# A change to a kernel

A Trainium2 kernel in raw Bass. Each change is traced through the code before it is run; then its result is given, and at the end why.

## The inputs

From the reference program:

~~~python
kernel_name = 'mk_conv_preact_d2_conv_nchw256_r2_dc9fe8'
~~~

The reference program's inputs, by name, type and shape:

~~~text
x: float32 [2, 128, 128, 128]
L0_conv_Wa: float32 [128, 128]
L0_conv_ba: float32 [128]
L0_conv_Wb: float32 [128, 128]
L0_conv_bb: float32 [128]
L0_conv_Wg: float32 [128, 128]
L0_conv_bg: float32 [128]
L0_conv_Wo: float32 [128, 128]
L0_conv_bo: float32 [128]
L1_conv_w_off: float32 [18, 128, 3, 3]
L1_conv_b_off: float32 [18]
L1_conv_w_def: float32 [128, 128, 3, 3]
~~~

## The kernel

This version passes the check below. Parts that the changes do not touch are left out, as marked.

~~~python
from contextlib import ExitStack
import concourse.bass as bass
from concourse import mybir
IMGS, CH, HH, WW = 2, 128, 128, 128
P = 128
GC = 4
GROUPS = IMGS * CH // GC
GPI = CH // GC
FG = GC * WW
TAPS, NOFF = 9, 18
REACH = 2
MARGIN = REACH + 1
BR, WC, UW = 8, 3, 64
RPI, SIDES = HH // BR, WW // UW
BPI = RPI * SIDES
BANDS = IMGS * BPI
WINDOWS = -(-UW // WC)
LASTC = UW - (WINDOWS - 1) * WC
SRC_R, SRC_C = BR + 2 * MARGIN, WC + 2 * MARGIN
NEAR_R = BR + 2 * REACH
WPIX = SRC_R * SRC_C
PADR = HH + 2 * MARGIN
ZC = (WINDOWS - 1) * WC + SRC_C
PADC = WW - UW + ZC
RB = 4
BLOCKS = -(-PADR // RB)
RING = 11
AHEAD = 3
BW = BR * UW
PAIRS = WINDOWS // 2
TGROUPS = -(-WINDOWS // 4)
BELOW_ALL = -1e30
EPS = 1e-5
TINY = 1e-30
ALU = mybir.AluOpType
ACT = mybir.ActivationFunctionType
AX = mybir.AxisListType
# ... lines 38 to 42 left out
CROWS = 4
Y_ROWS, X_ROWS = SRC_R * TAPS, SRC_C * TAPS
RAW_AT = 96
CONST_AT = RAW_AT + NOFF
SUM_ROWS = CONST_AT + 3
TROWS = 3
CHUNK = TROWS * BW
IN_OFF = 16 * 3
IN_SELECT, SELECT_STEPS = 16 * 9, 8
BAND_STEPS, ROW_STEPS = 12, 2 + 4 * TAPS
ABG_STEPS = 11
W_STEPS = 16
FINAL_STEPS = 14
KROWS = CONE + CROWS
AXIS_ROWS = 32
OWN = 3 * TAPS
PIXEL_SCALE, WEIGHT_TOP = 128.0, 8192.0
DEF, OFF = 0, 1
def wait(eng, sem, n):
    if isinstance(n, int) and n <= 0:
        return
    eng.wait_ge(sem, n)
def over(eng, first, last, end, step, body):
    for n in range(first):
        body(n, n % step)
    count = (end - first - last) // step * step
    with eng.Fori(0, count // step) as i:
        for u in range(step):
            body(i * step + (first + u), (first + u) % step)
    for n in range(first + count, end):
        body(n, n % step)
def preact_conv_kernel(nc, x, Wa, ba, Wb, bb, Wg, bg, Wo, bo, w_off, b_off, w_def,
                       ident_d, group_mask_d, select_d, select_all_d, coords_d, out):
    with ExitStack() as ctx:
        def sb(name, shape, dt=F32):
            return ctx.enter_context(nc.sbuf_tensor(name, shape, dt))
        def sem(name):
            return ctx.enter_context(nc.semaphore(name))
        x1_pad = nc.dram_tensor("x1_pad", [IMGS, CH, BLOCKS * RB, PADC], F32, kind="Internal").ap()
        hat_rows = [nc.dram_tensor("hat_y", [AHEAD, TROWS, SRC_R, CHUNK], F32, kind="Internal").ap(),
                    nc.dram_tensor("hat_x", [AHEAD, TROWS, SRC_C, CHUNK], F32, kind="Internal").ap()]
        pairs = [ctx.enter_context(nc.psum_tensor(f"pair{i}", [P, 2, 512], F32)) for i in range(2)]
        bank = [pairs[0][:, 0], pairs[0][:, 1], pairs[1][:, 0], pairs[1][:, 1]]
        bank += [ctx.enter_context(nc.psum_tensor(f"bank{i}", [P, 512], F32))[:]
                 for i in range(4, 8)]
        XR, BATCH = 8, 4
# ... lines 89 to 91 left out
        ones_row = sb("ones_row", [1, P])
        minus_half = sb("minus_half", [P, BATCH])
        minus_one = sb("minus_one", [P, 3])
        abg_space = sb("abg_space", [P, 6 * P])
        w_abg = abg_space[:, 0:3 * P].rearrange("p (j c) -> p j c", j=3)
# ... lines 97 to 104 left out
        all_b, all_o = sb("all_b", [P, P]), sb("all_o", [P, P])
        bias_off = sb("bias_off", [P, 1])
        w_hi, w_lo = (sb(n, [P, TAPS, P], F16) for n in ("w_hi", "w_lo"))
        woff = sb("woff", [P, TAPS, 2 * 32], F16)
        woff_hi, woff_lo = woff[:, :, 0:32], woff[:, :, 32:2 * 32]
        w_most = sb("w_most", [P, 2])
        w_top = sb("w_top", [1, 2])
        w_top_all, w_scale, unscale = (sb(n, [P, 2]) for n in ("w_top_all", "w_scale", "unscale"))
        select = sb("select", [SUM_ROWS, 2, P], F16)
        ramps = sb("ramps", [P, BW], BF16)
        BR2 = XR // BATCH
        XA = 6
# ... lines 117 to 128 left out
        xT_hi, xT_lo = (samples_lo[:].rearrange("p s k c -> p (s k c)")[:, i * FG:(i + 1) * FG]
                        for i in range(2))
        unused = samples_hi[:].rearrange("p s k c -> p (s k c)")[:, 0:16 * FG].bitcast(F32)
        x_bo = unused[:, 0:2 * FG].rearrange("p (s c) -> p s c", s=2)
        w_abg_work = unused[:, 7 * FG:7 * FG + 3 * P].rearrange("p (j c) -> p j c", j=3)
        xT, aT, gT, bm, gated = (unused[:, i * FG:(i + 1) * FG] for i in range(2, 7))
        hy_all, hx_all = (sb(n, [P, TAPS, BW]) for n in ("hy_all", "hx_all"))
        hy_flat, hx_flat = (t[:].rearrange("p k c -> p (k c)") for t in (hy_all, hx_all))
        x1g = (hy_flat[:, 0:BATCH * GC * PADC]
               .rearrange("p (s f w) -> p s f w", s=BATCH, f=GC))
        pad_rows = hx_flat[:, 0:MARGIN * PADC]
        s6 = sb("s6", [P, BATCH, 6])
        mv1 = sb("mv1", [P, BR2, BATCH, 2])
        mv2 = sb("mv2", [P, GROUPS, 2])
        mg2 = sb("mg2", [P, GROUPS, 2])
        devs = sb("devs", [P, GROUPS])
        devs2 = sb("devs2", [P, GROUPS])
        vare2 = sb("vare2", [P, GROUPS])
        picked = sb("picked", [P, 2, IMGS, GPI])
        stats_c = sb("stats_c", [P, 2, IMGS])
        norm_c = sb("norm_c", [P, 2, IMGS])
        norm_band = sb("norm_band", [P, 2, IMGS, BPI])
        raw = sb("raw", [P, RING * RB, PADC])
        far_raw = raw[:, 0:SRC_R, :].rearrange("p r w -> p (r w)")
        z_near = (abg_space[:, 0:(UW + 2) * (BR + 2)]
# ... lines 154 to 156 left out
        offs_hi, offs_lo = (sb(n, [SUM_ROWS, BW], F16) for n in ("offs_hi", "offs_lo"))
        farthest = sb("farthest", [P, BANDS])
        dist = sb("dist", [P, 2, BW])
        hats = sb("hats", [P, 2, BW])
# ... lines 161 to 164 left out
        select_all = (zT_flat[:, 2 * P:(2 + TAPS) * P].bitcast(BF16)
                      .rearrange("p (j c) -> p j c", j=NOFF))
        chosen = (zT_flat[:, (2 + TAPS) * P:(3 + TAPS) * P].bitcast(BF16)
                  .rearrange("p (h c) -> p h c", h=2))
        w_work = [weights[:, 0].rearrange("p k c -> p (k c)")[:, 0:TAPS * P],
# ... lines 170 to 183 left out
        band_row = sb("band_row", [P, 1])
        row_shift = sb("row_shift", [P, 1])
        middle = ramps[0:NOFF]
        parts = sb("parts", [P, BW], BF16)
        offs, rest = hy_all[0:NOFF, 0], hy_all[0:NOFF, 1]
        row_in, row_z, row_zT = (hy_all[:, 2, i * P:(i + 1) * P] for i in range(3))
        far_dist, far_hats, far_weights = hx_all[:, 0:2], hx_all[:, 2:4], weights[:, 1, 0]
        samples = weights[:, 0]
        in_f32 = sem("in_f32")
        in_off = sem("in_off")
        in_def = sem("in_def")
        const_set = sem("const_set")
        in_select = sem("in_select")
        select_set = sem("select_set")
        rows_spread = sem("rows_spread")
        rows_copied = sem("rows_copied")
        x_in = [sem(f"x_in{s}") for s in range(XR)]
        x1_out = [sem(f"x1_out{s}") for s in range(BATCH)]
        pad_set = sem("pad_set")
        pad_out = sem("pad_out")
        bn_done = sem("bn_done")
        mv_ready = sem("mv_ready")
        mean_summed = sem("mean_summed")
        mg_ready = sem("mg_ready")
        dev_ready = sem("dev_ready")
# ... lines 209 to 274 left out
        def after_wait(eng):
            eng.sem_inc(waits_taken, 1)
# ... lines 277 to 299 left out
        def batch_ahead(g, s):
            if s % BATCH != 2:
                return None
            if isinstance(g, int):
                c = g // BATCH + 1
                return (c, c % BR2) if c < GROUPS // BATCH else None
            return ((g - s) // BATCH + s // BATCH + 1, (s // BATCH + 1) % BR2)
        B_T, B_A, B_B, B_G, B_AB, B_O, B_ST, B_W = range(8)
        B_OFF, B_CONV, B_ZT, B_S = 0, 2, (3, 4), (5, 6, 7)
        def zT_copied(n, g):
            a = sum(1 for h in range(g + 1) if h % 2 == 0)
            v = g + 1 - a
            na = (TGROUPS + 1) // 2
            return n * na + a, n * (TGROUPS - na) + v
        def pairs_until(n, g):
            return PAIRS * n + min(2 * g + 2, PAIRS)
        def pair_before(n, p):
            return PAIRS * n + p - 3 if p > 2 else PAIRS * (n - 1) + (9, 10, 8)[p]
        def sampled_pair(b):
            return bank[B_S[b]][:, 0:TAPS * 2 * WC * BR].rearrange("p (k c) -> p k c", k=TAPS)
        ORDER = [(step[0], int(step[1:])) for step in (
            "h0 s0 s1 s2 k0 h1 c0 c1 T0 k1 s3 s4 z0 z1 O0 k2 s5 c2 c3 T1 k3 s6 P0 s7 c4 T2 k4 c5 s8 Q0 "
            "c6 k5 G0 T3 s9 k6 H0 c7 T4 k7 s10 c8 T5 k8 R0").split()]
        def hats_landed(n):
            return hat_out[n % AHEAD], 32 * (n // AHEAD + 1)
        def first_block(n):
            return n // BPI * BLOCKS + n % BPI // SIDES * (BR // RB)
        def last_unit(block):
            b = min(block % BLOCKS // (BR // RB), RPI - 1)
            return block // BLOCKS * BPI + b * SIDES + SIDES - 1
        def block_landed(block):
            return raw_in[block % RING], 16 * (block // RING + 1)
        def bands(eng, stages):
            ahead = {"c": -1, "s": 0, "k": 1, "T": 1, "z": 2, "h": 3, "O": 3, "P": 3, "Q": 3,
                     "G": 3, "H": 3, "R": 3}
            for n in range(-AHEAD, BANDS + 1):
                for kind, j in ORDER:
                    m = n + ahead[kind]
                    if kind in stages and 0 <= m < BANDS:
                        stages[kind](m, m % 2, j)
        block = ctx.enter_context(nc.Block())
        @block.sync
        def _(sp):
            def load_x(g, s):
                wait(sp, x_turned, g - XR + 1)
                wait(sp, xbo_ready, g - XR + 1)
                sp.dma_start(xg[:, s, :].rearrange("p (f w) -> p f w", f=GC),
                             x_groups[bass.ds(g, 1)].rearrange("g h f w -> (g h) f w")
                             ).then_inc(x_in[s], 16)
            for g in range(BATCH):
                load_x(g, g)
            for dst, src in ((w_abg[:, 0], Wa), (w_abg[:, 1], Wb), (w_abg[:, 2], Wg), (w_o[:], Wo),
                             (bias_a[:], ba.rearrange("(p a) -> p a", a=1)),
                             (bias_g[:], bg.rearrange("(p a) -> p a", a=1)),
                             (row_b[:], bb.rearrange("(a p) -> a p", a=1)),
                             (row_o[:], bo.rearrange("(a p) -> a p", a=1)),
                             (ident[:], ident_d), (group_mask[:], group_mask_d)):
                sp.dma_start(dst, src).then_inc(in_f32, 16)
            for g in range(BATCH, XR):
                load_x(g, g)
            sp.dma_start(w_offs, w_off).then_inc(in_off, 16)
            sp.wait_ge(const_set, 7)
            sp.dma_start(bias_off[0:NOFF, :],
                         b_off.rearrange("(p a) -> p a", a=1)).then_inc(in_off, 16)
            sp.dma_start(parts[CONE:KROWS, :], coords_d).then_inc(in_off, 16)
            sp.dma_start(w_defs, w_def).then_inc(in_def, 16)
            sp.dma_start(select_all, select_all_d).then_inc(in_def, 16)
            sp.wait_ge(select_set, 2)
            sp.dma_start(ramps[CONST_AT:SUM_ROWS, :], coords_d[0:3]).then_inc(in_select, 16)
            for axis, size in enumerate((SRC_R, SRC_C)):
                used = size * TAPS
                sp.dma_start(chosen[CONST_AT + 1 + axis:CONST_AT + 2 + axis, axis, 0:used],
                             coords_d[0:1, 0:used]).then_inc(in_select, 16)
                for g in range(TROWS):
                    at = g * TROWS * size
                    sp.dma_start(
                        chosen[CONST_AT:CONST_AT + 1, axis, at:at + TROWS * size]
                        .rearrange("p (o k) -> p o k", k=TROWS),
                        select_d[axis * AXIS_ROWS + OWN:axis * AXIS_ROWS + OWN + 1]
# ... lines 379 to 381 left out
                        allow_slow_non_contiguous=True).then_inc(in_select, 16)
            sp.wait_ge(pad_set, 1)
            for b in range(IMGS):
                for r in (0, PADR - MARGIN):
                    sp.dma_start(x1_pad[b, :, r:r + MARGIN, :].rearrange("c r w -> c (r w)"),
                                 pad_rows).then_inc(pad_out, 16)
                sp.dma_start(x1_pad[b, :, PADR:, :].rearrange("c r w -> c (r w)"),
                             pad_rows[:, 0:(BLOCKS * RB - PADR) * PADC]).then_inc(pad_out, 16)
            def store_x1(g, s):
                wait(sp, x1_ready, g + 1)
                sp.dma_start(x1_groups[bass.ds(g, 1), MARGIN:MARGIN + HH]
                             .rearrange("g r f w -> (g r) f w"),
                             x1g[:, s % BATCH]).then_inc(x1_out[s % BATCH], 16)
            def group(g, s):
                if isinstance(g, int) and g == 5:
                    sp.wait_ge(select_set, SELECT_STEPS - 1)
                    sp.dma_start(chosen[RAW_AT:RAW_AT + NOFF], chosen[0:NOFF]
                                 ).then_inc(in_select, 16)
                if not isinstance(g, int) or g + XR < GROUPS:
                    load_x(g + XR, s)
                if not isinstance(g, int) or g > 0:
                    store_x1(g - 1, (s - 1) % XR)
# ... lines 404 to 408 left out
            def load_block(block):
                if block >= IMGS * BLOCKS:
                    return
                if block >= RING:
                    sp.wait_ge(y_ready, last_unit(block - RING) + 1)
                slot = block % RING
                sp.dma_start(raw[:, slot * RB:(slot + 1) * RB, :].rearrange("p r w -> p (r w)"),
                             x1_pad[block // BLOCKS, :, block % BLOCKS * RB:(block % BLOCKS + 1) * RB, :]
                             .rearrange("c r w -> c (r w)")).then_inc(raw_in[slot], 16)
            def store_y(n):
                b = n // SIDES
                sp.wait_ge(y_ready, n + 1)
                sp.dma_start(out_v[b // RPI, :, b % RPI * BR * WW:(b % RPI + 1) * BR * WW],
                             y[:, b % 2, :]).then_inc(y_out[b % 2], 16)
            def spread_hats(n):
                sp.wait_ge(*hats_landed(n))
                for g in range(TROWS):
                    wait(sp, weights_ready, TAPS * (n - 1) + TROWS * (g + 1))
                    rows = [hat_rows[0][n % AHEAD, g, g:g + NEAR_R].rearrange("(r o) c -> r o c", o=1),
                            hat_rows[1][n % AHEAD, g].rearrange("(o r) c -> o r c", o=1)]
                    for dst, src in zip((hy_flat, hx_flat), rows):
                        sp.dma_start(dst[g * SRC_C:(g + NEAR_R) * SRC_C,
                                         g * CHUNK:(g + 1) * CHUNK],
                                     src.broadcast_to([NEAR_R, SRC_C, CHUNK])
                                     ).then_inc(hat_in[g], 16)
# ... lines 434 to 448 left out
            def reload_weights():
                sp.dma_start(w_defs, w_def).then_inc(g_w_in, 16)
                sp.dma_start(w_offs, w_off).then_inc(g_w_in, 16)
                sp.dma_start(select_all, select_all_d).then_inc(g_w_in, 16)
# ... lines 453 to 473 left out
        def _(pe):
            pe.wait_ge(const_set, 2)
            def spread_rows():
                pe.wait_ge(in_f32, 160)
                nc.tensor.matmul(bank[B_B][:, 0:P], ones_row[:], row_b[:], start=True, stop=True)
                nc.tensor.matmul(bank[B_B][:, P:2 * P], ones_row[:], row_o[:], start=True,
                                 stop=True).then_inc(rows_spread, 1)
            def mean_sum(c, s):
                wait(pe, mv_ready, BATCH * (c + 1))
                wait(pe, vare_ready, c)
                nc.tensor.matmul(bank[B_ST][:, 0:2 * BATCH], average[:],
                                 mv[:, s].rearrange("p g k -> p (g k)"), start=True,
                                 stop=True).then_inc(mean_summed, 1)
            def var_sum(c, s):
                wait(pe, dev2_ready, c + 1)
                nc.tensor.matmul(bank[B_ST][:, 2 * BATCH:3 * BATCH], average[:], dev2[:, s],
                                 start=True, stop=True).then_inc(var_summed, 1)
            def turn(g, s):
                wait(pe, xT_ready, g)
                if isinstance(g, int):
                    pe.wait_ge(x_in[s], 16 * (g // XR + 1))
                else:
                    pe.wait_ge(x_in[s], (g - s) * (16 // XR) + 16)
                for f in range(GC):
                    mm = nc.tensor.transpose(bank[B_T][:, f * P:(f + 1) * P],
                                             xg[:, s, f * WW:(f + 1) * WW], ident[:])
                mm.then_inc(x_turned, 1)
            def gate(g):
                wait(pe, gated_ready, g + 1)
                wait(pe, x1_ready, g)
                for f in range(GC):
                    mm = nc.tensor.matmul(bank[B_O][:, f * P:(f + 1) * P],
                                          gated[:, f * P:(f + 1) * P], w_o[:],
                                          start=True, stop=True)
                mm.then_inc(o_done, 1)
# ... lines 509 to 521 left out
            def group(g, s):
                known = isinstance(g, int)
                pe.wait_ge(xT_hi_ready, g + 1)
                wait(pe, aT_ready, g)
                wait(pe, gT_ready, g)
                for b, j in ((B_A, 0), (B_G, 2)):
                    nc.tensor.matmul(bank[b], w_abg_hi[:, j], xT_hi[:], start=True, stop=False)
                    nc.tensor.matmul(bank[b], w_abg_lo[:, j], xT_hi[:], start=False, stop=False)
                if not known or g + 1 < GROUPS:
                    turn(g + 1, (s + 1) % XR)
                pe.wait_ge(xT_lo_ready, g + 1)
                nc.tensor.matmul(bank[B_A], w_abg_hi[:, 0], xT_lo[:], start=False,
                                 stop=True).then_inc(a_done, 1)
                wait(pe, bm_ready, g)
                if known and g == 0:
                    pe.wait_ge(rows_copied, 1)
                for f in range(GC):
                    columns = slice(f * P, (f + 1) * P)
                    for i, (part, w) in enumerate(((xT_hi, w_abg_hi), (xT_hi, w_abg_lo),
                                                   (xT_lo, w_abg_hi))):
                        mm = nc.tensor.matmul(bank[B_B][:, columns], part[:, columns], w[:, 1],
                                              start=(i == 0), stop=(i == 2))
                mm.then_inc(b_done, 1)
                nc.tensor.matmul(bank[B_G], w_abg_hi[:, 2], xT_lo[:], start=False,
                                 stop=True).then_inc(g_done, 1)
                ahead = batch_ahead(g, s)
                if ahead:
                    mean_sum(*ahead)
                if not known or g > 0:
                    gate(g - 1)
                if ahead:
                    var_sum(*ahead)
                pe.wait_ge(aT_ready, g + 1)
                pe.wait_ge(bm_ready, g + 1)
                wait(pe, gated_ready, g)
                for f in range(GC):
                    mm = nc.tensor.matmul(bank[B_AB][:, f * P:(f + 1) * P],
                                          bm[:, f * P:(f + 1) * P], aT[:, f * P:(f + 1) * P],
                                          start=True, stop=True)
                mm.then_inc(ab_done, 1)
                if known and g == 4:
                    pe.wait_ge(scaling, 4)
                    for j in (DEF, OFF):
                        mm = nc.tensor.transpose(bank[B_W][0:1, j * P:(j + 1) * P],
                                                 w_most[:, j:j + 1], ident[:])
                    mm.then_inc(scaling, 1)
                elif known and g == 6:
                    pe.wait_ge(scaling, 6)
                    nc.tensor.matmul(bank[B_W][:, 0:2], ones_row[:], w_top[:], start=True,
                                     stop=True).then_inc(scaling, 1)
# ... lines 572 to 580 left out
            def conv(n, u, k):
                if k == 0:
                    wait(pe, lows_ready, PAIRS * (n + 1))
                    wait(pe, y_ready, n)
                for w_part, part in ((w_hi, samples_hi), (w_lo, samples_hi), (w_hi, samples_lo)):
                    mm = nc.tensor.matmul(bank[B_CONV], w_part[:, k, :], part[:, u, k, :],
                                          start=(k == 0 and (w_part, part) == (w_hi, samples_hi)),
                                          stop=(k == TAPS - 1 and part is samples_lo))
                if k == TAPS - 1:
                    mm.then_inc(conv_done, 1)
            def locate(n, u, _):
                pe.wait_ge(off_split, n + 1)
                wait(pe, dist_ready, n)
                for axis in range(2):
                    nc.tensor.matmul(pairs[0][:, axis, :], select[:, axis, :],
                                     offs_hi[:], start=True, stop=False)
                    mm = nc.tensor.matmul(pairs[0][:, axis, :], select[0:CONST_AT, axis, :],
                                          offs_lo[0:CONST_AT, :], start=False, stop=True)
                mm.then_inc(located, 1)
# ... lines 600 to 645 left out
            def convolve_offset_parts(n):
                products = [(z_hi, k, 2 * 32, k % 2 * 64) for k in range(TAPS)]
                products += [(z_lo, k, 32, (64, 0, 96, 32)[k % 4]) for k in range(TAPS)]
                for i, (pixels, k, width, at) in enumerate(products):
                    if i == TAPS:
                        pe.wait_ge(z_lo_ready, n + 1)
                    ky, kx = k // 3, k % 3
                    mm = nc.tensor.matmul(
                        bank[B_OFF][at:at + width, :].rearrange("p (w r) -> p w r", r=BR),
                        woff[:, k, 0:width], pixels[:, kx:kx + UW, ky:ky + BR],
                        start=(i < 2), stop=(i + 4 >= len(products)), tile_position=(0, at))
                return mm
            def offsets(n, u, _):
                pe.wait_ge(z_hi_ready, n + 1)
                wait(pe, dist_ready, n)
                convolve_offset_parts(n).then_inc(off_done, 1)
            pe.wait_ge(select_set, SELECT_STEPS)
            pe.wait_ge(scaling, W_STEPS)
            bands(pe, {"c": conv, "Q": locate, "s": sample, "T": turn_windows, "O": offsets})
            pe.wait_ge(far_step, 1)
            nc.tensor.transpose(bank[B_OFF][0:BANDS, 0:P], farthest[:],
                                ident[:]).then_inc(far_step, 1)
            pe.wait_ge(far_step, 3)
            nc.tensor.transpose(bank[B_OFF][0:1, 0:BANDS], far_band[:],
                                ident[0:BANDS, 0:BANDS]).then_inc(far_step, 1)
            def far_band_products(img, b, side, n):
# ... lines 672 to 676 left out
                with pe.Fori(0, HH) as h:
# ... lines 678 to 681 left out
                    for k in range(TAPS):
                        for d in range(2):
                            mm = nc.tensor.matmul(pairs[0][:, d, :],
                                                  select_all[0:KROWS, 2 * k + d, :],
                                                  parts[0:KROWS, :], start=True, stop=True)
                        mm.then_inc(g_coord_done, 1)
                        if k == 0:
# ... lines 689 to 692 left out
                pe.wait_ge(g_added, (n + 1) * HH * TAPS)
                for k in range(TAPS):
                    mm = nc.tensor.matmul(bank[B_CONV], w_defs[:, k, :], samples[:, k, :],
                                          start=(k == 0), stop=(k == TAPS - 1))
                mm.then_inc(g_conv_done, 1)
                pe.wait_ge(g_conv_done, n + 1)
                after_wait(pe)
            general(pe, far_band_products,
                    ((g_off_done, 1), (g_row_turned, HH), (g_coord_done, HH * TAPS),
                     (g_sampled, HH * TAPS), (g_conv_done, 1)))
        @block.scalar
        def _(act):
            act.wait_ge(in_f32, 160)
            def norm_x(g, s):
                wait(act, x_turned, g + 1)
                if isinstance(g, int):
                    act.wait_ge(nb_ready, g // BATCH + 1)
                else:
                    act.wait_ge(nb_ready, (g - s) // BATCH + s // BATCH + 1)
                wait(act, xT_lo_ready, g)
                nc.scalar.activation(xT[:], bank[B_T], ACT.Identity,
                                     bias=nbias[:, s // BATCH, s % BATCH:s % BATCH + 1],
                                     scale=rstd[:, s // BATCH, s % BATCH:s % BATCH + 1]
                                     ).then_inc(xT_ready, 1)
            def high_x(g):
                wait(act, xT_ready, g + 1)
                wait(act, g_done, g)
                nc.scalar.copy(xT_hi[:], xT[:]).then_inc(xT_hi_ready, 1)
            norm_x(0, 0)
            high_x(0)
            def group(g, s):
                ahead = not isinstance(g, int) or g + 1 < GROUPS
                if ahead:
                    norm_x(g + 1, (s + 1) % XR)
                act.wait_ge(a_done, g + 1)
                wait(act, ab_done, g)
                nc.scalar.activation(aT[:], bank[B_A], ACT.Identity, bias=bias_a[:],
                                     scale=abg_unscale[:, 0:1]).then_inc(aT_ready, 1)
                if ahead:
                    high_x(g + 1)
                act.wait_ge(g_done, g + 1)
                wait(act, gated_ready, g)
                nc.scalar.activation(gT[:], bank[B_G], ACT.Sigmoid, bias=bias_g[:],
                                     scale=abg_unscale[:, 2:3]).then_inc(gT_ready, 1)
# ... lines 737 to 781 left out
            def evict_offsets(n, u, _):
                act.wait_ge(off_done, n + 1)
                wait(act, off_split, n)
                nc.scalar.activation(offs4[0:CONST_AT, :], bank[B_OFF][0:CONST_AT, :], ACT.Identity,
                                     bias=bias_off[0:CONST_AT, :],
                                     scale=unscale[0:CONST_AT, OFF:OFF + 1]
                                     ).then_inc(off_evicted, 1)
            def distances(n, u, _):
                act.wait_ge(located, n + 1)
                wait(act, hats_ready, n)
                wait(act, reached, n)
                nc.scalar.activation(dist[:], pairs[0][:], ACT.Abs).then_inc(dist_ready, 1)
            def store_hats(n, u, _):
                wait(act, hats_ready, n + 1)
                for axis, rows in enumerate((Y_ROWS, X_ROWS)):
                    act.dma_start(hat_rows[axis][n % AHEAD].rearrange("g r (k c) -> (g r k) c", k=TROWS),
                                  hats[0:rows, axis, :]).then_inc(hat_out[n % AHEAD], 16)
            def copy_samples(n, u, p):
                b = p % 3
                wait(act, sampled, PAIRS * n + p + 1)
                if p == 0:
                    wait(act, conv_done, n - 1)
                c0, c1 = 2 * p * WC * BR, min(2 * (p + 1) * WC * BR, BW)
                nc.scalar.activation(samples_hi[:, u, :, c0:c1], sampled_pair(b)[:, :, 0:c1 - c0],
                                     ACT.Copy).then_inc(samples_ready, 1)
            def copy_windows(n, u, g):
                if g % 2:
                    return
                wait(act, z_turned, TGROUPS * n + g + 1)
                wait(act, sampled, pairs_until(n - 1, g))
                c = min(4, WINDOWS - 4 * g)
                nc.scalar.copy(zT[0:WPIX, 4 * g:4 * g + c, :].rearrange("p w c -> p (w c)"),
                               bank[B_ZT[0]][0:WPIX, 0:c * P]).then_inc(zT_a, 1)
            act.wait_ge(select_set, SELECT_STEPS)
            act.wait_ge(scaling, W_STEPS)
            act.wait_ge(final, FINAL_STEPS)
# ... lines 818 to 820 left out
        def _(dve):
            nc.vector.memset(average[:], 1.0 / P).then_inc(const_set, 1)
            nc.vector.memset(ones_row[:], 1.0).then_inc(const_set, 1)
            nc.vector.memset(minus_half[:], -0.5).then_inc(const_set, 1)
            def row_stats(g, s):
                if isinstance(g, int):
                    dve.wait_ge(x_in[s], 16 * (g // XR + 1))
                else:
                    dve.wait_ge(x_in[s], (g - s) * (16 // XR) + 16)
                nc.vector.bn_stats(st6[:, s, :], xg[:, s, :]).then_inc(bn_done, 1)
            def row_means(g, s):
                nc.vector.bn_aggr(mv[:, s // BATCH, s % BATCH, :], st6[:, s, :]).then_inc(mv_ready, 1)
            def deviations(c, s):
                dve.wait_ge(mean_summed, c + 1)
                nc.vector.tensor_copy(mg[:, s].rearrange("p g k -> p (g k)"),
                                      bank[B_ST][:, 0:2 * BATCH]).then_inc(mg_ready, 1)
                dve.wait_ge(mg_ready, c + 1)
                nc.vector.tensor_tensor(dev[:, s], mv[:, s, :, 0], mg[:, s, :, 0],
                                        ALU.subtract).then_inc(dev_ready, 1)
                dve.wait_ge(dev_ready, c + 1)
                nc.vector.tensor_tensor(dev2[:, s], dev[:, s], dev[:, s],
                                        ALU.mult).then_inc(dev2_ready, 1)
            def variance(c, s):
                dve.wait_ge(var_summed, c + 1)
                nc.vector.scalar_tensor_tensor(
                    out=spread[:, s], in0=bank[B_ST][:, 2 * BATCH:3 * BATCH], scalar=EPS,
                    in1=mg[:, s, :, 1], op0=ALU.add, op1=ALU.add).then_inc(spread_ready, 1)
                dve.wait_ge(spread_ready, c + 1)
                nc.vector.tensor_scalar(vare[:, s], spread[:, s], PIXEL_SCALE ** -2, None,
                                        ALU.mult).then_inc(vare_ready, 1)
            def norm_bias(c, s):
                dve.wait_ge(rstd_ready, c + 1)
                nc.vector.scalar_tensor_tensor(
                    out=nbias[:, s], in0=mg[:, s, :, 0], scalar=-1.0,
                    in1=rstd[:, s], op0=ALU.mult, op1=ALU.mult).then_inc(nb_ready, 1)
            def add_x(g, s):
# ... lines 857 to 861 left out
                else:
                    dve.wait_ge(x1_out[r], (g - r) * (16 // BATCH))
                h = x1g[:, r, :, MARGIN:MARGIN + WW]
                nc.vector.tensor_tensor(
                    h, bank[B_O].rearrange("p (f w) -> p f w", f=GC),
                    x_bo[:, s % 2, :].rearrange("p (f w) -> p f w", f=GC),
                    ALU.add).then_inc(x1_ready, 1)
                dve.wait_ge(x1_ready, g + 1)
                nc.vector.bn_stats(s6[:, r, :], h).then_inc(bn2_done, 1)
            def x1_means(g, s):
                nc.vector.bn_aggr(mv1[:, s // BATCH, s % BATCH, :],
                                  s6[:, s % BATCH, :]).then_inc(mv1_ready, 1)
            def keep_x1_means(g, s):
                dve.wait_ge(mv1_ready, g + 1)
                nc.vector.tensor_copy(
                    mv2[:, bass.ds(g - (BATCH - 1), BATCH), :].rearrange("p g k -> p (g k)"),
                    mv1[:, s // BATCH].rearrange("p g k -> p (g k)")).then_inc(mv2_ready, BATCH)
            def scale_abg():
                dve.wait_ge(in_f32, 160)
                nc.vector.scalar_tensor_tensor(out=w_abg_work[:], in0=w_abg[:], scalar=-1.0,
                                               in1=w_abg[:], op0=ALU.mult,
                                               op1=ALU.max).then_inc(abg, 1)
                dve.wait_ge(abg, 1)
                nc.vector.tensor_reduce(abg_most[:], w_abg_work[:], AX.X,
                                        ALU.max).then_inc(abg, 1)
                dve.wait_ge(abg, 3)
                nc.vector.tensor_reduce(
                    abg_top[:], bank[B_W][0:1, 0:3 * P].rearrange("p (j c) -> p j c", j=3),
                    AX.X, ALU.max).then_inc(abg, 1)
                dve.wait_ge(abg, 5)
                nc.vector.tensor_scalar(abg_top_all[:], bank[B_W][:, 0:3], TINY, None,
                                        ALU.max).then_inc(abg, 1)
                dve.wait_ge(abg, 7)
                nc.vector.tensor_scalar(abg_unscale[:], abg_top_all[:],
                                        1 / (PIXEL_SCALE * WEIGHT_TOP), None, ALU.mult)
                for j in range(3):
                    ins = nc.vector.tensor_scalar(w_abg_work[:, j], w_abg[:, j],
                                                  abg_scale[:, j:j + 1], WEIGHT_TOP, ALU.mult,
                                                  ALU.mult)
                ins.then_inc(abg, 2)
                dve.wait_ge(abg, 9)
                nc.vector.tensor_copy(w_abg_hi[:], w_abg_work[:]).then_inc(abg, 1)
                dve.wait_ge(abg, 10)
                nc.vector.tensor_tensor(w_abg_lo[:], w_abg_work[:], w_abg_hi[:],
                                        ALU.subtract).then_inc(abg, 1)
            def scale_weights(g):
# ... lines 908 to 919 left out
                elif g == 4:
                    dve.wait_ge(select_set, 2)
                    for axis, size in enumerate((SRC_R, SRC_C)):
                        for t in range(TROWS):
                            at = t * TROWS * size
                            ins = nc.vector.tensor_copy(
                                chosen[0:RAW_AT, axis, at:at + TROWS * size]
                                .rearrange("p (o k) -> p o k", k=TROWS),
                                select_all[0:RAW_AT, :, 0:size]
                                .rearrange("p (g k d) o -> p g d o k", g=TROWS, d=2)[:, t, axis])
                        ins.then_inc(select_set, 1)
                    for q in range(0, RAW_AT, 32):
                        nc.vector.tensor_copy(chosen[q:q + 32, 1, RAW_AT:RAW_AT + NOFF],
                                              ident[q:q + 32, q:q + NOFF]).then_inc(select_set, 1)
                elif g == 5:
                    dve.wait_ge(scaling, 5)
# ... lines 936 to 938 left out
                elif g == 6:
                    dve.wait_ge(in_select, IN_SELECT + 16)
                    nc.vector.tensor_copy(select[:], chosen[0:SUM_ROWS])
                    nc.vector.tensor_copy(offs_hi[RAW_AT:SUM_ROWS, :],
                                          ramps[RAW_AT:SUM_ROWS, :]).then_inc(select_set, 1)
                elif g == 7:
                    dve.wait_ge(scaling, 7)
                    nc.vector.tensor_scalar(w_top_all[:], bank[B_W][:, 0:2], TINY, None,
                                            ALU.max).then_inc(scaling, 1)
            for g in range(XA):
                row_stats(g, g)
                dve.wait_ge(bn_done, g + 1)
                row_means(g, g)
                if g == BATCH - 1:
                    deviations(0, 0)
                    variance(0, 0)
                    norm_bias(0, 0)
                    nc.vector.memset(x1g, BELOW_ALL).then_inc(const_set, 1)
                    nc.vector.memset(woff[:], 0.0)
                    nc.vector.memset(bias_off[:], 0.0)
                    nc.vector.memset(chosen, 0.0).then_inc(select_set, 1)
                    nc.vector.memset(ramps[:], 0.0).then_inc(select_set, 1)
                    nc.vector.memset(farthest[:], 0.0)
                    nc.vector.memset(minus_one[:], -1.0).then_inc(const_set, 1)
                    nc.vector.memset(parts[0:64, :], 0.0).then_inc(const_set, 1)
                    nc.vector.memset(parts[64:128, :], 0.0).then_inc(const_set, 1)
                    nc.vector.memset(pad_rows, BELOW_ALL).then_inc(pad_set, 1)
                    dve.wait_ge(rows_spread, 1)
                    nc.vector.tensor_copy(all_b[:], bank[B_B][:, 0:P])
                    nc.vector.tensor_copy(all_o[:], bank[B_B][:, P:2 * P]
                                          ).then_inc(rows_copied, 1)
                    dve.wait_ge(rows_copied, 1)
                    dve.wait_ge(const_set, 7)
                    scale_abg()
            def group(g, s):
                known = isinstance(g, int)
                ahead = not known or g + XA < GROUPS
                t = (s + XA) % XR
                behind = not known or g > 0
                batch = batch_ahead(g, s)
                if batch:
                    deviations(*batch)
                dve.wait_ge(b_done, g + 1)
                wait(dve, ab_done, g)
                nc.vector.scalar_tensor_tensor(
                    out=bm[:].rearrange("p (f l) -> p f l", f=GC),
                    in0=bank[B_B].rearrange("p (f l) -> p f l", f=GC),
                    scalar=abg_unscale[:, 1:2],
                    in1=all_b[:].rearrange("p (f l) -> p f l", f=1).broadcast_to([P, GC, P]),
                    op0=ALU.mult, op1=ALU.add).then_inc(bm_ready, 1)
                if ahead:
                    row_stats(g + XA, t)
                if batch:
                    variance(*batch)
                if behind:
                    if ahead:
                        dve.wait_ge(bn_done, g + XA + 1)
                    add_x(g - 1, (s - 1) % XR)
                if ahead:
                    if not behind:
                        dve.wait_ge(bn_done, g + XA + 1)
                    row_means(g + XA, t)
                if batch:
                    norm_bias(*batch)
                dve.wait_ge(ab_done, g + 1)
                dve.wait_ge(gT_ready, g + 1)
                wait(dve, o_done, g)
                if behind:
                    dve.wait_ge(bn2_done, g)
                nc.vector.tensor_tensor(gated[:], bank[B_AB], gT[:],
                                        ALU.mult).then_inc(gated_ready, 1)
                if behind:
                    x1_means(g - 1, (s - 1) % XR)
                    if s % BATCH == 0:
                        keep_x1_means(g - 1, (s - 1) % XR)
                if known:
                    scale_weights(g)
# ... lines 1016 to 1058 left out
            def split_offsets(n, u, _):
                dve.wait_ge(off_evicted, n + 1)
                wait(dve, located, n)
                nc.vector.tensor_copy(offs_hi[0:CONST_AT, :], offs4[0:CONST_AT, :]
                                      ).then_inc(off_high, 1)
                dve.wait_ge(off_high, n + 1)
                nc.vector.tensor_tensor(offs_lo[0:CONST_AT, :], offs4[0:CONST_AT, :],
                                        offs_hi[0:CONST_AT, :], ALU.subtract).then_inc(off_split, 1)
            def make_hats(n, u, _):
                dve.wait_ge(dist_ready, n + 1)
                if n > 0:
                    dve.wait_ge(*hats_landed(n - 1))
                nc.vector.tensor_scalar(hats[:], dist[:], -1.0, 0.0, ALU.add,
                                        ALU.min).then_inc(hats_ready, 1)
            def reach_of(n, u, _):
                dve.wait_ge(dist_ready, n + 1)
                nc.vector.tensor_reduce(farthest[RAW_AT:CONST_AT, bass.ds(n, 1)],
                                        dist[RAW_AT:CONST_AT, 1, :], AX.X,
                                        ALU.max).then_inc(reached, 1)
            def copy_samples_lo(n, u, p):
                b = p % 3
                wait(dve, samples_ready, PAIRS * n + p + 1)
                if p == 0:
                    wait(dve, conv_done, n - 1)
                c0, c1 = 2 * p * WC * BR, min(2 * (p + 1) * WC * BR, BW)
                nc.vector.scalar_tensor_tensor(
                    out=samples_lo[:, u, :, c0:c1], in0=sampled_pair(b)[:, :, 0:c1 - c0],
                    scalar=1.0, in1=samples_hi[:, u, :, c0:c1],
                    op0=ALU.mult, op1=ALU.subtract).then_inc(lows_ready, 1)
            def split_z(n, u, half):
                if half == 0:
                    return
                dve.wait_ge(z_hi_ready, n + 1)
                nc.vector.tensor_tensor(z_lo[:], z_near[:], z_hi[:],
                                        ALU.subtract).then_inc(z_lo_ready, 1)
            def copy_windows(n, u, g):
                if g % 2 == 0:
                    return
                dve.wait_ge(z_turned, TGROUPS * n + g + 1)
                wait(dve, sampled, pairs_until(n - 1, g))
                c = min(4, WINDOWS - 4 * g)
                nc.vector.tensor_copy(zT[0:WPIX, 4 * g:4 * g + c, :].rearrange("p w c -> p (w c)"),
                                      bank[B_ZT[1]][0:WPIX, 0:c * P]).then_inc(zT_v, 1)
# ... lines 1102 to 1137 left out
            def free_row():
                dve.sem_inc(g_row_ready, 1)
            def first_row():
                nc.vector.memset(band_row[:], -1.0 - BR).then_inc(band_row_set, 1)
            def next_row(img, b):
                dve.wait_ge(band_row_set, img + b + 1)
                nc.vector.tensor_scalar(band_row[:], band_row[:], float(BR), None,
                                        ALU.add).then_inc(band_row_set, 1)
                dve.wait_ge(band_row_set, img + b + 2)
                after_wait(dve)
            def far_band_weights(img, b, side, n):
                steps = n * (BAND_STEPS + HH * ROW_STEPS)
                def step(ins, j, base=None):
                    ins.then_inc(g_step, 1)
                    dve.wait_ge(g_step, (steps if base is None else base) + j)
# ... lines 1153 to 1161 left out
                dve.wait_ge(g_off_done, n + 1)
                step(nc.vector.tensor_scalar(offs, bank[B_OFF][0:NOFF, :], bias_off[0:NOFF, :], None,
                                             ALU.add), 3)
                for j in (1, 2, 3):
                    step(nc.vector.tensor_tensor(
                        offs, bank[B_OFF][32 * j:32 * j + NOFF, :], offs, ALU.add), 3 + j)
                step(nc.vector.tensor_copy(parts[PART0:PART0 + NOFF, :], offs), 7)
                step(nc.vector.tensor_tensor(rest, offs, parts[PART0:PART0 + NOFF, :],
                                             ALU.subtract), 8)
                step(nc.vector.tensor_copy(middle, rest), 9)
                step(nc.vector.tensor_tensor(parts[PART2:PART2 + NOFF, :], rest, middle,
                                             ALU.subtract), 10)
                nc.vector.tensor_copy(parts[PART1:PART1 + NOFF, :],
                                      middle).then_inc(g_coords_ready, 1)
                step(nc.vector.memset(samples[:], 0.0), 11)
# ... lines 1177 to 1213 left out
                    res[:, 0, :].rearrange("p (r w) -> p r w", r=BR),
                    bank[B_CONV].rearrange("p (w r) -> p r w", r=BR),
                    ALU.add).then_inc(g_y_ready, 1)
                dve.wait_ge(g_y_out, 16 * n + 16)
                after_wait(dve)
            general(dve, far_band_weights,
                    ((g_z_ready, 1), (g_coords_ready, 1), (g_row_ready, HH), (g_zT_ready, HH),
                     (g_weights_ready, HH * TAPS), (g_added, HH * TAPS), (g_y_ready, 1),
                     (g_step, BAND_STEPS + HH * ROW_STEPS)),
                    free_row, first_row, next_row)
        @block.gpsimd
        def _(pool):
            pool.wait_ge(const_set, 3)
            def inverse_root(c, s):
                pool.wait_ge(vare_ready, c + 1)
                nc.gpsimd.tensor_tensor(rstd[:, s], vare[:, s], minus_half[:, 0:BATCH],
                                        ALU.pow).then_inc(rstd_ready, 1)
            inverse_root(0, 0)
            pool.wait_ge(rows_copied, 1)
            pool.wait_ge(const_set, 7)
            pool.wait_ge(abg, 6)
            nc.gpsimd.tensor_tensor(abg_scale[:], abg_top_all[:], minus_one[:],
                                    ALU.pow).then_inc(abg, 1)
            def low_x(g):
                wait(pool, xT_hi_ready, g + 1)
                nc.gpsimd.tensor_tensor(xT_lo[:], xT[:], xT_hi[:],
                                        ALU.subtract).then_inc(xT_lo_ready, 1)
            low_x(0)
            def group(g, s):
                if not isinstance(g, int) or g + 1 < GROUPS:
                    low_x(g + 1)
                if isinstance(g, int):
                    pool.wait_ge(x_in[s], 16 * (g // XR + 1))
                else:
                    pool.wait_ge(x_in[s], (g - s) * (16 // XR) + 16)
                wait(pool, x1_ready, g - 1)
                nc.gpsimd.tensor_tensor(
                    x_bo[:, s % 2, :].rearrange("p (f w) -> p f w", f=GC),
                    xg[:, s, :].rearrange("p (f w) -> p f w", f=GC),
                    all_o[:].rearrange("p (f l) -> p f l", f=1).broadcast_to([P, GC, P]),
                    ALU.add).then_inc(xbo_ready, 1)
                if batch_ahead(g, s):
                    inverse_root(*batch_ahead(g, s))
                step = g - (GROUPS - XR) if isinstance(g, int) else None
                if step == 0:
                    pool.wait_ge(scaling, 8)
                    nc.gpsimd.tensor_tensor(w_scale[:], w_top_all[:], minus_one[:, 0:2],
                                            ALU.pow).then_inc(scaling, 1)
                elif step == 1:
                    pool.wait_ge(scaling, 9)
                    for j in (DEF, OFF):
                        nc.gpsimd.tensor_scalar(
                            w_work[j], w_flat[j], w_scale[:, j:j + 1], WEIGHT_TOP,
                            ALU.mult, ALU.mult).then_inc(scaling, 1)
                elif step == 2:
                    pool.wait_ge(scaling, 11)
                    for j in (DEF, OFF):
                        nc.gpsimd.tensor_copy(w_his[j], w_split[j]).then_inc(scaling, 1)
                elif step == 3:
                    pool.wait_ge(scaling, 13)
                    for j in (DEF, OFF):
                        nc.gpsimd.tensor_tensor(w_los[j], w_split[j], w_his[j],
                                                ALU.subtract).then_inc(scaling, 1)
                    nc.gpsimd.tensor_scalar(
                        unscale[:], w_top_all[:], 1 / (PIXEL_SCALE * WEIGHT_TOP), None,
                        ALU.mult).then_inc(scaling, 1)
            over(pool, XR, XR, GROUPS, XR, group)
            pool.wait_ge(final, 10)
            nc.gpsimd.tensor_tensor(norm_c[:, 0, :], stats_c[:, 0, :], minus_half[:, 0:IMGS],
                                    ALU.pow).then_inc(final, 1)
            def weigh(n, u, k):
                if k % TROWS == 0:
                    pool.wait_ge(hat_in[k // TROWS], 32 * n + 32)
                if k == 0:
                    wait(pool, sampled, PAIRS * (n - 1))
                nc.gpsimd.tensor_tensor(weights[0:WPIX, u, k, :], hy_all[0:WPIX, k, :],
                                        hx_all[0:WPIX, k, :], ALU.mult).then_inc(weights_ready, 1)
            bands(pool, {"k": weigh})
def kernel(x, L0_conv_Wa, L0_conv_ba, L0_conv_Wb, L0_conv_bb, L0_conv_Wg, L0_conv_bg, L0_conv_Wo,
           L0_conv_bo, L1_conv_w_off, L1_conv_b_off, L1_conv_w_def):
# ... lines 1294 to 1328 left out
    args = [nc.dram_tensor(n, a.shape, mybir.dt.from_np(a.dtype), kind="ExternalInput").ap()
            for n, a in arrays.items()]
    out = nc.dram_tensor("out", (IMGS, CH, HH, WW), F32, kind="ExternalOutput").ap()
# ... lines 1332 to 1334 left out
~~~

## The check

Each version is built for the chip and then run in the instruction-level simulator with its race detector on. The run must end, and the outputs must be finite and agree with the reference within bounds. A version can fail by a data race, a semaphore race, a deadlock, NaN or inf, wrong values, a read of memory that it has not written, or a refusal by the build. The simulator fills memory that was never written with NaN and refuses most reads of bytes that still belong to an earlier tile.

## Change 1, to the kernel above

~~~diff
--- before.py
+++ after.py
@@ -138,6 +138,7 @@
                .rearrange("p (s f w) -> p s f w", s=BATCH, f=GC))
         pad_rows = hx_flat[:, 0:MARGIN * PADC]
         s6 = sb("s6", [P, BATCH, 6])
+        sigmoid_of = sb("sigmoid_of", [P, 1])
         mv1 = sb("mv1", [P, BR2, BATCH, 2])
         mv2 = sb("mv2", [P, GROUPS, 2])
         mg2 = sb("mg2", [P, GROUPS, 2])
@@ -193,6 +194,7 @@
         in_off = sem("in_off")
         in_def = sem("in_def")
         const_set = sem("const_set")
+        cleared = sem("cleared")
         in_select = sem("in_select")
         select_set = sem("select_set")
         rows_spread = sem("rows_spread")
@@ -318,7 +320,7 @@
         def sampled_pair(b):
             return bank[B_S[b]][:, 0:TAPS * 2 * WC * BR].rearrange("p (k c) -> p k c", k=TAPS)
         ORDER = [(step[0], int(step[1:])) for step in (
-            "h0 s0 s1 s2 k0 h1 c0 c1 T0 k1 s3 s4 z0 z1 O0 k2 s5 c2 c3 T1 k3 s6 P0 s7 c4 T2 k4 c5 s8 Q0 "
+            "h0 s0 s1 s2 k0 h1 c0 c1 T0 k1 s3 s4 z0 z1 O0 k2 s5 P0 c2 c3 T1 k3 s6 s7 c4 T2 k4 c5 s8 Q0 "
             "c6 k5 G0 T3 s9 k6 H0 c7 T4 k7 s10 c8 T5 k8 R0").split()]
         def hats_landed(n):
             return hat_out[n % AHEAD], 32 * (n // AHEAD + 1)
@@ -358,7 +360,7 @@
             for g in range(BATCH, XR):
                 load_x(g, g)
             sp.dma_start(w_offs, w_off).then_inc(in_off, 16)
-            sp.wait_ge(const_set, 7)
+            sp.wait_ge(cleared, 4)
             sp.dma_start(bias_off[0:NOFF, :],
                          b_off.rearrange("(p a) -> p a", a=1)).then_inc(in_off, 16)
             sp.dma_start(parts[CONE:KROWS, :], coords_d).then_inc(in_off, 16)
@@ -702,6 +704,8 @@
                      (g_sampled, HH * TAPS), (g_conv_done, 1)))
         @block.scalar
         def _(act):
+            act.wait_ge(const_set, 3)
+            nc.scalar.activation(sigmoid_of[:], minus_half[:, 0:1], ACT.Sigmoid)
             act.wait_ge(in_f32, 160)
             def norm_x(g, s):
                 wait(act, x_turned, g + 1)
@@ -876,7 +880,7 @@
                 nc.vector.tensor_copy(
                     mv2[:, bass.ds(g - (BATCH - 1), BATCH), :].rearrange("p g k -> p (g k)"),
                     mv1[:, s // BATCH].rearrange("p g k -> p (g k)")).then_inc(mv2_ready, BATCH)
-            def scale_abg():
+            def largest_abg():
                 dve.wait_ge(in_f32, 160)
                 nc.vector.scalar_tensor_tensor(out=w_abg_work[:], in0=w_abg[:], scalar=-1.0,
                                                in1=w_abg[:], op0=ALU.mult,
@@ -884,6 +888,7 @@
                 dve.wait_ge(abg, 1)
                 nc.vector.tensor_reduce(abg_most[:], w_abg_work[:], AX.X,
                                         ALU.max).then_inc(abg, 1)
+            def scale_abg():
                 dve.wait_ge(abg, 3)
                 nc.vector.tensor_reduce(
                     abg_top[:], bank[B_W][0:1, 0:3 * P].rearrange("p (j c) -> p j c", j=3),
@@ -952,23 +957,14 @@
                 if g == BATCH - 1:
                     deviations(0, 0)
                     variance(0, 0)
+                    largest_abg()
                     norm_bias(0, 0)
-                    nc.vector.memset(x1g, BELOW_ALL).then_inc(const_set, 1)
-                    nc.vector.memset(woff[:], 0.0)
-                    nc.vector.memset(bias_off[:], 0.0)
-                    nc.vector.memset(chosen, 0.0).then_inc(select_set, 1)
-                    nc.vector.memset(ramps[:], 0.0).then_inc(select_set, 1)
-                    nc.vector.memset(farthest[:], 0.0)
-                    nc.vector.memset(minus_one[:], -1.0).then_inc(const_set, 1)
-                    nc.vector.memset(parts[0:64, :], 0.0).then_inc(const_set, 1)
-                    nc.vector.memset(parts[64:128, :], 0.0).then_inc(const_set, 1)
-                    nc.vector.memset(pad_rows, BELOW_ALL).then_inc(pad_set, 1)
                     dve.wait_ge(rows_spread, 1)
                     nc.vector.tensor_copy(all_b[:], bank[B_B][:, 0:P])
                     nc.vector.tensor_copy(all_o[:], bank[B_B][:, P:2 * P]
                                           ).then_inc(rows_copied, 1)
                     dve.wait_ge(rows_copied, 1)
-                    dve.wait_ge(const_set, 7)
+                    dve.wait_ge(cleared, 4)
                     scale_abg()
             def group(g, s):
                 known = isinstance(g, int)
@@ -1223,6 +1219,16 @@
                     free_row, first_row, next_row)
         @block.gpsimd
         def _(pool):
+            nc.gpsimd.memset(minus_one[:], -1.0).then_inc(cleared, 1)
+            nc.gpsimd.memset(bias_off[:], 0.0)
+            nc.gpsimd.memset(parts[0:64, :], 0.0).then_inc(cleared, 1)
+            nc.gpsimd.memset(parts[64:128, :], 0.0).then_inc(cleared, 1)
+            nc.gpsimd.memset(chosen, 0.0).then_inc(select_set, 1)
+            nc.gpsimd.memset(ramps[:], 0.0).then_inc(select_set, 1)
+            nc.gpsimd.memset(pad_rows, BELOW_ALL).then_inc(pad_set, 1)
+            nc.gpsimd.memset(farthest[:], 0.0)
+            nc.gpsimd.memset(woff[:], 0.0)
+            nc.gpsimd.memset(x1g, BELOW_ALL).then_inc(cleared, 1)
             pool.wait_ge(const_set, 3)
             def inverse_root(c, s):
                 pool.wait_ge(vare_ready, c + 1)
@@ -1230,7 +1236,6 @@
                                         ALU.pow).then_inc(rstd_ready, 1)
             inverse_root(0, 0)
             pool.wait_ge(rows_copied, 1)
-            pool.wait_ge(const_set, 7)
             pool.wait_ge(abg, 6)
             nc.gpsimd.tensor_tensor(abg_scale[:], abg_top_all[:], minus_one[:],
                                     ALU.pow).then_inc(abg, 1)
~~~

### Trace

1. The hunks in order.
- New SBUF tensor `sigmoid_of` [P, 1], 4 bytes per partition.
- New semaphore `cleared`.
- `ORDER`: `P0` moves from after `s6` to after `s5`, ahead of `c2 c3 T1 k3 s6`; touches `off_evicted`, `off_split`, `offs4`.
- SP waits `cleared >= 4` in place of `const_set >= 7` before loading `bias_off` and `parts`.
- ACT gains `wait_ge(const_set, 3)` and a Sigmoid of `minus_half[:, 0:1]` into `sigmoid_of`.
- `scale_abg` is split; its first two instructions become `largest_abg` (`w_abg_work`, `abg_most`, `abg`).
- DVE calls `largest_abg()` before `norm_bias(0, 0)`, loses ten memsets, and waits `cleared >= 4`.
- Pool gains those ten memsets at its head (`cleared`, `select_set`, `pad_set`).
- Pool loses `pool.wait_ge(const_set, 7)`.

2. Counts. `cleared` is raised by the memsets of `minus_one`, `parts[0:64]`, `parts[64:128]` and `x1g`: 4, and both waits ask for 4. `const_set` now tops out at 3 (`average`, `ones_row`, `minus_half`). The printed waits on 7 were on SP, DVE and Pool; two are rewritten and one is removed. The remaining printed ones ask for 2 and 3. `select_set` still gets 2 from the memsets, 2 + 3 at g == 4 and 1 at g == 6, giving `SELECT_STEPS` = 8. No printed wait is left unreachable.

3. Legality. All memset targets are SBUF, so the GpSimd ban on PSUM is not touched. `parts[64:128]` starts at partition 64. `sigmoid_of` is fp32 SBUF; its input is written by the third `const_set` memset and read after `act.wait_ge(const_set, 3)`. The activation has no increment, and no printed line reads or rewrites `sigmoid_of`. Growth is too small to sum.

4. Can two sets of increments meet a `select_set` wait? SP waits for 2 before the `ramps` and `chosen` DMAs. The next increments come from DVE at g == 4, behind `dve.wait_ge(select_set, 2)`. So 2 can only be the two Pool memsets, and `chosen` and `ramps` are both complete.

5. SP and `cleared >= 4`. `parts` is covered directly, since both of its memsets increment. `bias_off` has no increment of its own; it is issued second, and three later Pool instructions increment. Each Q7 core takes its instructions in queue order and an instruction completes only when all eight cores are done, so the increment of the `x1g` memset, issued last, stands behind it on each core's partitions. The DMA into `bias_off[0:NOFF]` follows that wait.

6. DVE and `cleared >= 4`. The wait stands at g == 3 of the opening loop, before `scale_abg()` and every `group`. The first DVE write into `x1g` is `add_x(0)` in group 1, after the wait. `farthest` is written by `reach_of` later still. The memsets have no wait in front of them, so the wait closes no cycle. `x1g` lies in `hy_all` and `pad_rows` in `hx_all`; `store_x1` waits `x1_ready`, and the pad stores wait `pad_set >= 1`, still raised by the `pad_rows` memset itself. `chosen` is carved from `zT_flat` at (2 + TAPS)·P to (3 + TAPS)·P, just past `select_all`, so the `select_all` load does not overlap it.

7. `largest_abg` moved up. It keeps `dve.wait_ge(in_f32, 160)` and `dve.wait_ge(abg, 1)`. It writes `w_abg_work`, columns 7·FG onward of `unused`, which no earlier printed line uses. The PE step that takes `abg` from 2 to 3 is not printed. PE's `const_set >= 2` and `in_f32` waits do not depend on anything placed after the new call.

8. The removed `pool.wait_ge(const_set, 7)`. It ordered the writer of `minus_one` before `nc.gpsimd.tensor_tensor(abg_scale[:], abg_top_all[:], minus_one[:], ALU.pow)`. The writer is now on Pool, and Pool never waits on `cleared` itself. The Trainium skill page "GPSIMD Engine Reference" warns that consecutive Pool instructions are no barrier between the cores, and that a wait on the producer's completion semaphore is what orders them. So program order is not relied on here, and the question is whether a chain of waits remains.

9. The chain. The memset raises `cleared` on completion. DVE passes `dve.wait_ge(cleared, 4)`, then enters `scale_abg`: `dve.wait_ge(abg, 3)`, the reduce into `abg_top` raises `abg` to 4, `dve.wait_ge(abg, 5)`, and the `tensor_scalar` into `abg_top_all` raises it to 6. Pool's `pool.wait_ge(abg, 6)` is met only by that last increment, which is issued after the `cleared` wait. The read of `minus_one` is therefore ordered after its memset through DVE. The later read `minus_one[:, 0:2]` and the Pool writes `w_his`, `w_los` (whose definitions are not printed, but which may lie in `woff`) come after the same `abg >= 6` wait, which sits behind all four `cleared` increments, the last issued after the `woff` memset.

10. Is `P` an ACT stage? The ACT and DVE `bands` dictionaries are left out. By the order O, P, Q, G, H, R and their common look-ahead of 3, `split_offsets` is the function whose waits fit `P`, behind `evict_offsets` at `O`. Both are traced on their own waits.

11. `P0` earlier, for loop step n and m = n + 3. `evict_offsets(m)` waits `off_done >= m + 1` and `off_split >= m`. `O0` still precedes `P0` in `ORDER`; `split_offsets(m - 1)` belongs to the previous step. `split_offsets(m)` waits `off_evicted >= m + 1` and `located >= m`; `locate(m - 1)` is also in the previous step. At n = -3, m = 0: `off_done >= 1` and `off_evicted >= 1`; the waits on `off_split` and `located` are skipped. At n = 10, m = 13: `off_done >= 14`, `off_split >= 13`, `located >= 13`. BANDS = 2·16·2 = 64, so the last is m = 63 at n = 60: `off_done >= 64`. Every wait is met by a stage earlier in the one shared sequence, so no cycle forms.

12. Does PE need ACT or DVE work now placed behind `P0` in order to reach `O0`? PE runs `s0 s1 s2 c0 c1 T0 s3 s4 O0`. What moved behind `P0` is the `T1` copy and the `s6` copies, needed by PE stages after `O0`. `offsets` waits on `z_hi_ready`, `z_lo_ready` (from `h1`) and `dist_ready >= m` from the previous step.

13. Bank safety. `B_OFF` is bank 0, `pairs[0][:, 0]`. The ACT read follows `off_done`; the next PE write is `locate(m)`, behind `off_split >= m + 1`, itself behind `off_evicted`. `offs4` is guarded by `off_split`, `offs_hi` by `located`. The waits lie inside the functions and move with them. `sample` and `turn_windows` are partly left out; the printed names give them banks 5 to 7 and 3 to 4.

14. Weighing. No printed line gives a deadlock, an ambiguous wait or an illegal operand. The riskiest new access is Pool's read of `minus_one` without its own wait; `dve.wait_ge(cleared, 4)` followed by `pool.wait_ge(abg, 6)` closes it. Next are the unincremented memsets of `bias_off`, `farthest` and `woff`, closed by the final `cleared` increment on the `x1g` memset. The version is expected to pass; a data race on one of these is the likeliest failure otherwise.

Verdict before the run: it passes the check (chance of passing: 80 in 100).

### Result

The version failed with a data race.

~~~text
RaceCondition: Serialization hazard (Pool instruction with Q7 core 4 writing SBUF partitions 64-79 then Pool instruction with Q7 core 0 writing SBUF partitions 64-79): the earlier instruction is Pool instruction #6 and engine Pool is only synchronized with Pool instructions through #4 when the current instruction issues; two Q7 cores both reading, or both writing, the same 16 SBUF partitions at the same time can corrupt data and hang the Pool engine (seen on trn2 hardware). Make the Pool engine wait for the earlier instruction's completion before it issues the current one.
Earlier instruction:
I-19168 :  PL Memset out=[dt.float32@bias_off_set:[[1, 128], [1, 1]]] mode=Const constant=0 
Current instruction:
I-19170 :  PL Memset out=[dt.bfloat16@parts_set+32768:[[512, 64], [1, 512]]] mode=Const constant=0  update:S[cleared]++1
~~~

## Trying a fix

The message sets Pool instruction #6, `nc.gpsimd.memset(bias_off[:], 0.0)`, against the current `nc.gpsimd.memset(parts[64:128, :], 0.0)`; Pool is synchronized only through #4. Cores are counted from the operand's start partition. From partition 0, core 4 writes 64-79; from partition 64, core 0 writes them. No wait separates the two, so both cores may write at once. Change 1 set this off by moving the split `parts` memsets from DVE to Pool. The `chosen` memset, issued next from partition 0, would clash in the same way. A repair can use one core mapping throughout, or a wait or an explicit drain on each side of the odd memset. Clearing all of `parts` from partition 0 removes both clashes. Its increment must be 2, since SP and DVE wait for `cleared >= 4`. No other printed Pool operand starts above partition 0.

~~~diff
--- before.py
+++ after.py
@@ -1222,6 +1222,5 @@
             nc.gpsimd.memset(minus_one[:], -1.0).then_inc(cleared, 1)
             nc.gpsimd.memset(bias_off[:], 0.0)
-            nc.gpsimd.memset(parts[0:64, :], 0.0).then_inc(cleared, 1)
-            nc.gpsimd.memset(parts[64:128, :], 0.0).then_inc(cleared, 1)
+            nc.gpsimd.memset(parts[:], 0.0).then_inc(cleared, 2)
             nc.gpsimd.memset(chosen, 0.0).then_inc(select_set, 1)
             nc.gpsimd.memset(ramps[:], 0.0).then_inc(select_set, 1)
~~~

Every printed Pool memset now starts at partition 0, so each core keeps the same 16 partitions. `cleared` receives 1 + 2 + 1 = 4, so both waits remain reachable and still require the last memset. No SBUF is added. The remaining risk is a fault hidden behind this early stop: an alias of `offs4` or a cleared tensor in a left-out line, or a hazard from the earlier `P0`. The printed waits support a pass. Chance of passing: 85 in 100.

The patched version passed the check.

The run confirms the repair: one memset of `parts` from partition 0 cures the fault and keeps all the clears on Pool, with no wait added. The patched version was not run on a chip. It gives up only the separate completion of the two halves, on which no printed line waits. It is not the only repair: waits on both sides of the odd memset, or clearing `parts[64:128]` on VectorE again at the cost of part of the move, would also keep the two cores apart, and neither was run. The increment of 2 is needed only because the waits for 4 were left as they are. The clash with the `chosen` memset, read from the code, was not tested alone.

## Why change 1 failed

The deciding rule comes from the message: two Q7 cores must not write the same 16 partitions at once, even in different tensors. The Trainium skill page "GPSIMD Engine Reference" states that consecutive Pool instructions are no barrier between cores.

In the kernel before the change both halves of `parts` were cleared by `nc.vector.memset`, where no Q7 core takes part.

The message reports corruption and Pool hangs seen on trn2; a chip was not run.

The trace in hindsight. Step 3 noted "`parts[64:128]` starts at partition 64" and drew nothing from it. It was the only moved memset with a nonzero start partition, with no Pool wait before it; comparing start partitions across the ten memsets would have singled it out.

Step 5 is right that the last increment stands behind the `bias_off` memset: each core works in queue order and all eight must finish, whichever partitions each serves. It did not ask whether two cores could write the same partitions before that increment. Step 8 applied the no-barrier warning only to the read of `minus_one`, and never asked what the missing barrier means for the memsets among themselves. Step 14 therefore ranked the wrong risks: it named the `bias_off` memset only for its missing increment.

The counts of steps 2 and 11 hold on recount: `cleared` 4, `select_set` 8, BANDS 64. The risks step 14 named, the `minus_one` read and the unincremented memsets of `bias_off`, `farthest` and `woff`, stand unchanged in the patched version and were not flagged there.

To carry over. When instructions move from VectorE to GpSimd, compare the start partitions of all Pool operands whose instructions have no completion wait between them, adjacent or not; here the `parts[0:64]` memset stood between the two that clashed. By the message the hazard holds for two cores both reading as well as both writing. One that starts at another partition, with no wait on the earlier ones' completion, can put two Q7 cores on the same 16 partitions even when the tensors differ.
